# A change to a kernel

A Trainium2 kernel in Tile for eight cores. Each change is traced through the code before it is run; then its result is given, and at the end why.

## The inputs

From the reference program:

~~~python
kernel_name = 'mk_early_fusion_d1_tok_img1024_r4_8d2848'
~~~

The reference program's inputs, by name, type and shape, before any split over the cores:

~~~text
x: bfloat16 [16, 3, 96, 96]
txt: bfloat16 [16, 128, 256]
L0_tok_W: bfloat16 [768, 256]
L0_tok_b: bfloat16 [256]
L0_tok_cls_token: bfloat16 [1, 1, 256]
L0_attn_W_qkv: bfloat16 [768, 256]
L0_attn_W_o: bfloat16 [256, 256]
L0_ffn_router_w: bfloat16 [256, 8]
L0_ffn_w1: bfloat16 [8, 256, 1024]
L0_ffn_b1: bfloat16 [8, 1024]
L0_ffn_w2: bfloat16 [8, 1024, 256]
L0_ffn_b2: bfloat16 [8, 256]
L0_ffn_gamma: bfloat16 [8, 256]
L0_ffn_beta: bfloat16 [8, 256]
~~~

## The kernel

This version passes the check below.

~~~python
import numpy as np
import ml_dtypes
import concourse.bass as bass
import concourse.tile as tile
from concourse import mybir
from concourse.libnrt import PhysicalAddress, get_fabric
from concourse.replica_groups import logical_to_physical_core_id
BF = mybir.dt.bfloat16
F32 = mybir.dt.float32
U32 = mybir.dt.uint32
ALU = mybir.AluOpType
ACTF = mybir.ActivationFunctionType
AX = mybir.AxisListType
D = 256
NT = 357
H = 16
NEG = -1.0e30
E = 8
C = 128
def input_shard_spec():
    ax = ("core_a", "core_b", "hbm")
    return {"x": (ax, None, None, None), "txt": (ax, None, None)}
def _tables():
    bf = ml_dtypes.bfloat16
    ident = np.eye(128)
    upper = np.triu(np.ones((128, 128)), 1)
    ones = np.ones((128, 128))
    iota1 = np.tile(np.arange(1, 129)[None, :], (128, 1))
    p = np.arange(128)
    negt = np.where(p[:, None] > p[None, :], NEG, 0.0)
    negi = np.where((p[:, None] % 64) > np.arange(64)[None, :], NEG, 0.0)
    ind = np.zeros((128, 128))
    for b in range(2):
        ind[0, 64 * b + 1 : 64 * b + 37] = 1
        ind[1, 64 * b] = 1
    pos = np.zeros(NT)
    for b in range(2):
        pos[b * 128 : (b + 1) * 128] = 37 + np.arange(128)
        pos[256 + 64 * b : 256 + 64 * b + 37] = np.arange(37)
    dd = p % 16
    freq = 10000.0 ** ((dd // 2 * 2) / 16.0)
    ang = pos[None, :] / freq[:, None]
    sgn = np.where(dd % 2 == 0, -1.0, 1.0)[:, None]
    cosT = np.cos(ang)
    sinT = np.sin(ang) * sgn
    blob0 = np.concatenate([ident, ind], axis=1).astype(bf)
    iota2 = np.repeat(iota1, 2, axis=1)
    blob = np.concatenate([cosT, sinT, negt, negi, upper, ones, iota2], axis=1).astype(bf)
    iota8 = np.tile(np.arange(8)[None, None, :], (128, 3, 1)).astype(np.float64)
    for r in list(range(37, 64)) + list(range(101, 128)):
        iota8[r, 2, :] = -1
    pm = np.stack([((p // 16) % 2 == 0), ((p // 16) % 2 == 1)], axis=1).astype(np.float64)
    f32 = np.concatenate([pm, iota8.reshape(128, 24), ident], axis=1).astype(np.float32)
    return blob0, blob, f32
def kernel(tc, ins, outs):
    nc = tc.nc
    out = outs[0]
    blob0_np, blob_np, f32_np = _tables()
    blob0_d = nc.inline_tensor(blob0_np, name="cblob0")
    blob_d = nc.inline_tensor(blob_np, name="cblob")
    f32_d = nc.inline_tensor(f32_np, name="cf32")
    def after(later, earlier):
        tc.add_manual_dep(
            later.ins, earlier.ins.name,
            mybir.DependencyInfo(mybir.DependencyClass.NoSync, mybir.DependencyReason.DATA),
            reason="bank order",
        )
    with tc.tile_pool(name="cst", bufs=1) as cst, tc.tile_pool(name="wk", bufs=2) as wk, \
            tc.tile_pool(name="py", bufs=1, space=bass.MemoryType.PSUM) as py:
        pa_cm = tc.tile_pool(name="pa", bufs=1, space=bass.MemoryType.PSUM)
        pools = {"ps": pa_cm.__enter__()}
        def big(name):
            return pools["ps"].tile([128, 1024], F32, name=name, tag="big", bufs=2)
        def small(name, shape=(128, 512), dt=F32):
            return pools["ps"].tile(list(shape), dt, name=name, tag="small", bufs=2)
        Y = [py.tile([128, 512], F32, name=f"Y{b}", tag=f"y{b}", bufs=1) for b in range(2)]
        class Pin:
            def __init__(self, eng):
                self.eng = eng
            def __getattr__(self, name):
                f = getattr(self.eng, name)
                return lambda *a, **k: tc.keep_in_program_order(f(*a, **k))
        ve, ac, te, pl = Pin(nc.vector), Pin(nc.scalar), Pin(nc.tensor), Pin(nc.gpsimd)
        mm = te.matmul
        blob0 = cst.tile([128, 256], BF, name="blob0")
        blob = cst.tile([128, blob_np.shape[1]], BF, name="blob")
        f32c = cst.tile([128, f32_np.shape[1]], F32, name="f32c")
        ident = blob0[:, 0:128]
        ind = blob0[0:2, 128:256]
        cosT = blob[:, 0:NT]
        sinT = blob[:, NT : 2 * NT]
        q0 = 2 * NT
        negt = blob[:, q0 : q0 + 128]
        negi = blob[:, q0 + 128 : q0 + 192]
        upper = blob[:, q0 + 192 : q0 + 320]
        ones = blob[:, q0 + 320 : q0 + 448]
        iota2 = blob[:, q0 + 448 : q0 + 704].rearrange("p (c two) -> p c two", two=2)
        pm = f32c[:, 0:2]
        i8 = f32c[:, 2:26].rearrange("p (t e) -> p t e", e=8)
        identf = f32c[:, 26:154]
        wz = cst.tile([128, 256], BF, name="wz")
        nc.vector.memset(wz[:], 0.0)
        def warm(n, start=False):
            for _ in range(n):
                mm(Y[1][:, 288:512], lhsT=wz[:, 0:128], rhs=wz[:, 0:224], start=start, stop=True, skip_group_check=True)
        warm(1, True)
        warm(15)
        X = cst.tile([48, 2, 1024], BF, name="X")
        Wt = cst.tile([48, 16, 256], BF, name="Wt")
        txt = cst.tile([128, 2, 256], BF, name="txt")
        bc = cst.tile([2, 256], BF, name="bc")
        wq = cst.tile([128, 6, 256], BF, name="wq")
        wo = cst.tile([128, 2, 256], BF, name="wo")
        mhalf = cst.tile([128, 2], F32, name="mhalf")
        pl.memset(mhalf[:, 0:1], -0.5)
        pl.memset(mhalf[:, 1:2], float(np.e))
        ve.memset(X[:, :, 0:16], 0.0)
        ve.memset(X[:, :, 592:1024], 0.0)
        xin = ins["x"]
        def load_x(eng, c, b):
            eng.dma_start(
                X[c * 16 : c * 16 + 16, b, 16:592].rearrange("i (hp w) -> i hp w", w=96),
                xin[b, c].rearrange("(hp i) w -> i hp w", i=16),
            )
        nc.scalar.dma_start(txt[:], ins["txt"].rearrange("b t d -> t b d"))
        nc.scalar.dma_start(wq[:], ins["L0_attn_W_qkv"].rearrange("(j p) i -> p j i", p=128))
        nc.sync.dma_start(blob0[:], blob0_d[:, :])
        for b in range(2):
            for c in range(3):
                load_x(nc.sync, c, b)
            if b == 0:
                nc.sync.dma_start(Wt[:], ins["L0_tok_W"].rearrange("(p j) e -> p j e", j=16))
        tc.keep_in_program_order(nc.scalar.preload_act_table(ACTF.Exp))
        nc.gpsimd.dma_start(blob[:], blob_d[:, :])
        nc.gpsimd.dma_start(f32c[:], f32_d[:, :])
        nc.sync.dma_start(bc[0:1, :], ins["L0_tok_b"].rearrange("(o e) -> o e", o=1))
        nc.sync.dma_start(bc[1:2, :], ins["L0_tok_cls_token"].rearrange("a b e -> (a b) e"))
        nc.sync.dma_start(wo[:], ins["L0_attn_W_o"].rearrange("(j p) i -> p j i", p=128))
        rwb = cst.tile([128, 2, 8], BF, name="rwb")
        nc.sync.dma_start(rwb[:], ins["L0_ffn_router_w"].rearrange("(k p) e -> p k e", p=128))
        b1r = cst.tile([64, 128], BF, name="b1r")
        nc.sync.dma_start(b1r[:], ins["L0_ffn_b1"].rearrange("e (j p) -> (e j) p", p=128))
        b2 = cst.tile([8, 256], BF, name="b2")
        nc.sync.dma_start(b2[:], ins["L0_ffn_b2"][:, :])
        def stats(src, eps, nm):
            st = wk.tile([128, 6], F32, name="st" + nm, tag="st", bufs=6)
            mv = wk.tile([128, 2], F32, name="mv" + nm, tag="mv", bufs=6)
            ve.bn_stats(st[:], src)
            ve.bn_aggr(mv[:], st[:])
            return mv
        def rstd(dst, mv, eps):
            veps = wk.tile([128, 1], F32, name="ve", tag="ve", bufs=6)
            ve.tensor_scalar(veps[:], mv[:, 1:2], eps, None, ALU.add)
            pl.tensor_tensor(dst, veps[:], mhalf[:, 0:1], ALU.pow)
        XT = cst.tile([128, 2, 384], BF, name="XT")
        xns = {}
        def ln1_stats(src):
            rs = wk.tile([128, 1], F32, name="rs1", tag="rs", bufs=6)
            mv = stats(src, 1e-5, "1")
            rstd(rs[:], mv, 1e-5)
            return mv, rs
        def ln1_apply(t, src, st):
            mv, rs = st
            xn = wk.tile([128, 256], BF, name="xn", tag="xn", bufs=3)
            ve.tensor_scalar(xn[:], src, mv[:, 0:1], rs[:], ALU.subtract, ALU.mult)
            xns[t] = xn
        def ln1_transpose(t, copy=None):
            pt = small("pxt", (128, 1024), BF)
            for kb in range(2):
                te.transpose(pt[:, kb * 128 : (kb + 1) * 128], xns[t][:, kb * 128 : (kb + 1) * 128], ident)
            (copy or ac.copy)(XT[:, :, t * 128 : (t + 1) * 128], pt[:, 0:256].rearrange("p (k t) -> p k t", k=2))
        Kr = cst.tile([128, 2, NT], BF, name="Kr")
        Qe = cst.tile([128, 2, NT], BF, name="Qe")
        Qo = cst.tile([128, 2, NT], BF, name="Qo")
        Qs = (Qe, Qo)
        def vproj(t, dsts, copy=None, pv=None):
            pv = small("pv") if pv is None else pv
            for kb in range(2):
                mm(pv[:, 0:256], lhsT=XT[:, kb, t * 128 : (t + 1) * 128], rhs=WT[:, kb, 512:768],
                   start=(kb == 0), stop=(kb == 1))
            for dst, lo, hi in dsts:
                (copy or ac.copy)(dst, pv[lo:hi, 0:256].rearrange("p (h d) -> p h d", d=16))
        def qk_mm(pq, lo, n, isq):
            jb = 0 if isq else 2
            for w, W in enumerate((WT, WS)):
                for j in range(2):
                    for kb in range(2):
                        mm(pq[:, w, j, :], lhsT=W[:, kb, (jb + j) * 128 : (jb + j + 1) * 128],
                           rhs=XT[:, kb, lo : lo + n], start=(kb == 0), stop=(kb == 1))
            return pq
        def rope_copy(pqv, n):
            cp = wk.tile([128, 2, 2, 256], BF, name="tcp", tag="tcp", bufs=2)
            for w in (1, 0):
                ac.copy(cp[:, w, :, 0:n], pqv[:, w, :, 0:n])
            return cp
        def rope_mult(src, lo, n, eng):
            ta = wk.tile([128, 2, 256], BF, name="ta", tag="ta", bufs=2)
            tb = wk.tile([128, 2, 256], BF, name="tb", tag="tb", bufs=2)
            cs = cosT[:, lo : lo + n].unsqueeze(1).to_broadcast([128, 2, n])
            sn = sinT[:, lo : lo + n].unsqueeze(1).to_broadcast([128, 2, n])
            eng.tensor_tensor(tb[:, :, 0:n], src[:, 1, :, 0:n], sn, ALU.mult)
            ve.tensor_tensor(ta[:, :, 0:n], src[:, 0, :, 0:n], cs, ALU.mult)
            return ta, tb
        def rope_sum(tt, n):
            ta, tb = tt
            qr = wk.tile([128, 2, 256], BF, name="qr", tag="qr", bufs=2)
            ve.tensor_tensor(qr[:, :, 0:n], ta[:, :, 0:n], tb[:, :, 0:n], ALU.add)
            return qr
        def rope_split(qr, lo, n):
            for par in range(2):
                ve.tensor_scalar(Qs[par][:, :, lo : lo + n], qr[:, :, 0:n], pm[:, par : par + 1], None, ALU.mult)
        def rope_add(tt, lo, n, isq):
            if isq:
                rope_split(rope_sum(tt, n), lo, n)
            else:
                ta, tb = tt
                ve.tensor_tensor(Kr[:, :, lo : lo + n], ta[:, :, 0:n], tb[:, :, 0:n], ALU.add)
        def raw_transpose(hv):
            tt = wk.tile([128, 256], BF, name="tt", tag="tt", bufs=4)
            pt = small("ptt", (128, 1024), BF)
            for kb in range(2):
                te.transpose(pt[:, kb * 128 : (kb + 1) * 128], hv[:, kb * 128 : (kb + 1) * 128], ident)
            return tt, pt
        WT = cst.tile([128, 2, 768], BF, name="WT")
        WS = cst.tile([128, 2, 512], BF, name="WS")
        WoT = cst.tile([128, 2, 256], BF, name="WoT")
        stat = [ln1_stats(txt[:, t, :]) for t in range(2)]
        V = cst.tile([128, 2, H, 17], BF, name="V")
        V2 = cst.tile([128, 2, H, 17], BF, name="V2")
        PII = cst.tile([128, H, 64], BF, name="PII")
        pl.memset(V[:, :, :, 16:17], 1.0)
        pl.memset(V2[:], 0.0)
        for b in range(2):
            pl.memset(V2[64 * b : 64 * b + 37, b, :, 16:17], 1.0)
        pl.memset(PII[:], 1.0)
        beta = cst.tile([128, 256], BF, name="beta")
        pl.memset(beta[:], 0.0)
        gam = cst.tile([128, 8, 256], BF, name="gam")
        w1s, w2s = [], []
        for e in range(E):
            w1 = cst.tile([128, 2, 1024], BF, name=f"w1_{e}")
            nc.sync.dma_start(w1[:], ins["L0_ffn_w1"][e].rearrange("(k p) f -> p k f", p=128))
            w2 = cst.tile([128, 8, 256], BF, name=f"w2_{e}")
            nc.sync.dma_start(w2[:], ins["L0_ffn_w2"][e].rearrange("(j p) d -> p j d", p=128))
            w1s.append(w1)
            w2s.append(w2)
            if e == 1:
                nc.sync.dma_start(beta[0:8, :], ins["L0_ffn_beta"][:, :])
                nc.sync.dma_start(
                    gam[:].rearrange("p e d -> p (e d)"),
                    ins["L0_ffn_gamma"].rearrange("e d -> (e d)").partition_broadcast(128),
                )
        TT = [[], [], []]
        raw = [raw_transpose(txt[:, t, :]) for t in range(2)]
        for t in range(2):
            ln1_apply(t, txt[:, t, :], stat[t])
            TT[t].append(raw[t][0])
            ve.tensor_copy(raw[t][0][:], raw[t][1][:, 0:256])
        warm(4)
        pwt = big("pwt")
        pts = [pwt[:, kb * 512 : kb * 512 + 512].bitcast(BF) for kb in range(2)]
        for kb in range(2):
            for j in range(6):
                te.transpose(pts[kb][:, j * 128 : (j + 1) * 128], wq[:, j, kb * 128 : (kb + 1) * 128], ident)
        ln1_transpose(0)
        ln1_transpose(1)
        warm(4)
        ve.tensor_copy(WT[:, 1, 0:512], pts[1][:, 0:512])
        ac.copy(WT[:, 0, 0:512], pts[0][:, 0:512])
        def swapped(kb):
            sv = WS[:, kb, :].rearrange("p (i two) -> p i two", two=2)
            pv = WT[:, kb, 0:512].rearrange("p (i two) -> p i two", two=2)
            ve.tensor_copy(sv[:, :, 0], pv[:, :, 1])
            ve.tensor_copy(sv[:, :, 1], pv[:, :, 0])
        swapped(1)
        swapped(0)
        ve.tensor_copy(WT[:, 1, 512:768], pts[1][:, 512:768])
        ac.copy(WT[:, 0, 512:768], pts[0][:, 512:768])
        qbuf = [big(f"pqk{i}") for i in range(2)]
        pk = qk_mm(qbuf[0][:].rearrange("p (w j n) -> p w j n", w=2, j=2), 0, 256, False)
        rk = rope_copy(pk, 256)
        pq = qk_mm(qbuf[1][:].rearrange("p (w j n) -> p w j n", w=2, j=2), 0, 256, True)
        rq = rope_copy(pq, 256)
        tk = rope_mult(rk, 0, 256, pl)
        pe = small("pe")
        Xv = X[:].rearrange("p b (t j) -> p b t j", j=16)
        for j in range(16):
            mm(pe[:, 0:256], lhsT=Xv[:, :, :, j], rhs=Wt[:, j, :], start=(j == 0), stop=False)
        mm(pe[:, 0:256], lhsT=ind, rhs=bc[:], start=False, stop=True)
        def hidx(g, kt, par):
            return kt * 8 + 2 * g + par
        order = [(g, kt, par) for g in range(4) for kt in range(2) for par in range(2)]
        PT = [cst.tile([128, H, 128], BF, name=f"PT{b}") for b in range(2)]
        PI = cst.tile([128, H, 128], BF, name="PI")
        def txt_mask(nm):
            sc = big(nm)
            for g2 in range(2):
                mm(sc[:, g2 * 512 : g2 * 512 + 512], lhsT=ident, rhs=negt.unsqueeze(1).to_broadcast([128, 4, 128]),
                   start=True, stop=False, skip_group_check=True)
            return sc
        def txt_score(b, gg, sc):
            for kt in range(2):
                for par in range(2):
                    for g2 in range(2):
                        g = gg * 2 + g2
                        o = g2 * 512 + (kt * 2 + par) * 128
                        mm(sc[:, o : o + 128],
                           lhsT=Kr[32 * g : 32 * g + 32, kt, b * 128 : b * 128 + 128],
                           rhs=Qs[par][32 * g : 32 * g + 32, kt, b * 128 : b * 128 + 128],
                           start=False, stop=True, tile_position=(32 * g, 0), skip_group_check=True)
            ac.activation(
                PT[b][:, gg * 8 : gg * 8 + 8, :].rearrange("p s q -> p (s q)"), sc[:], ACTF.Exp, scale=0.25)
        def av_txt(b):
            avv = Y[b][:, 0:272].rearrange("p (h d) -> p h d", d=17)
            for s, hh in enumerate(order):
                mm(avv[:, hidx(*hh), :], lhsT=PT[b][:, s, :], rhs=V[:, b, hidx(*hh), :],
                   start=(s == 0), stop=False, skip_group_check=True)
        def av_img(b, gg):
            avv = Y[b][:, 0:272].rearrange("p (h d) -> p h d", d=17)
            for s in range(gg * 8, gg * 8 + 8):
                mm(avv[:, hidx(*order[s]), :], lhsT=PI[0:101, s, :], rhs=V2[0:101, b, hidx(*order[s]), :],
                   start=False, stop=True, skip_group_check=True)
        def img_score(gg):
            sc = big("sc")
            for g2 in range(2):
                mm(sc[0:101, g2 * 512 : g2 * 512 + 148], lhsT=ident[:, 0:101],
                   rhs=negi[:, 0:37].unsqueeze(1).to_broadcast([128, 4, 37]),
                   start=True, stop=False, skip_group_check=True)
            for kt in range(2):
                for par in range(2):
                    for b in range(2):
                        m = 64 if b == 0 else 37
                        for g2 in range(2):
                            g = gg * 2 + g2
                            o = g2 * 512 + (kt * 2 + par) * 37
                            mm(sc[64 * b : 64 * b + m, o : o + 37],
                               lhsT=Kr[32 * g : 32 * g + 32, kt, 256 + 64 * b : 256 + 64 * b + m],
                               rhs=Qs[par][32 * g : 32 * g + 32, kt, 256 + 64 * b : 256 + 64 * b + 37],
                               start=False, stop=True, tile_position=(32 * g, 64 * b), skip_group_check=True)
            ac.activation(
                PII[0:101, gg * 8 : gg * 8 + 8, 0:37].rearrange("p (g s) q -> p g s q", g=2),
                sc[0:101, :].rearrange("p (g r) -> p g r", g=2)[:, :, 0:148].rearrange("p g (s q) -> p g s q", q=37),
                ACTF.Exp, scale=0.25)
        def cross_score(gg):
            sc = big("sc")
            for kt in range(2):
                for par in range(2):
                    for b in range(2):
                        m = 64 if b == 0 else 37
                        for g2 in range(2):
                            g = gg * 2 + g2
                            o = g2 * 512 + (kt * 2 + par) * 128
                            mm(sc[64 * b : 64 * b + m, o : o + 128],
                               lhsT=Kr[32 * g : 32 * g + 32, kt, 256 + 64 * b : 256 + 64 * b + m],
                               rhs=Qs[par][32 * g : 32 * g + 32, kt, b * 128 : b * 128 + 128],
                               start=True, stop=True, tile_position=(32 * g, 64 * b))
            ac.activation(
                PI[0:101, gg * 8 : gg * 8 + 8, :].rearrange("p s q -> p (s q)"), sc[0:101, :], ACTF.Exp, scale=0.25)
        bT = cst.tile([128, 80], F32, name="bT")
        b1T, b2T = bT[:, 0:64], bT[:, 64:80]
        rwc = cst.tile([128, 2, 8], F32, name="rwc")
        rws = cst.tile([128, 2, 2, 8], BF, name="rws")
        Wrf = cst.tile([128, 2, 8], F32, name="Wrf")
        Wrs = cst.tile([128, 2, 2, 8], BF, name="Wrs")
        h2s = cst.tile([128, 2, 256], BF, name="h2s")
        hsplit = [[txt[:, 0, :]], [txt[:, 1, :]], [h2s[:, 0, :], h2s[:, 1, :]]]
        def split(dh, dl, src):
            ve.tensor_copy(dh, src)
            ve.tensor_tensor(dl, src, dh, ALU.subtract)
        sc00 = txt_mask("sc00")
        tq = rope_mult(rq, 0, 256, ve)
        h2 = cst.tile([128, 256], F32, name="h2")
        qr = rope_sum(tq, 256)
        rope_add(tk, 0, 256, False)
        rope_split(qr, 0, 256)
        mv2e = stats(pe[:, 0:256], 1e-5, "1")
        ac.copy(h2[:], pe[:, 0:256])
        rs2e = wk.tile([128, 1], F32, name="rs1", tag="rs", bufs=6)
        rstd(rs2e[:], mv2e, 1e-5)
        stat2 = (mv2e, rs2e)
        for b in range(2):
            vproj(b, [(V[:, b, :, 0:16], 0, 128)], ve.tensor_copy, Y[b][:, 0:256])
        pr = small("prm")
        for kb in range(2):
            mm(pr[:, 0:8], lhsT=ones, rhs=rwb[:, kb, :], start=(kb == 0), stop=(kb == 1))
        sc01 = txt_mask("sc01")
        txt_score(0, 0, sc00)
        txt_score(0, 1, sc01)
        ln1_apply(2, h2[:], stat2)
        ln1_transpose(2, ve.tensor_copy)
        pim = [small(f"pqi{i}")[:, 0:404].rearrange("p (w j n) -> p w j n", w=2, j=2) for i in range(2)]
        for kb in range(2):
            ve.scalar_tensor_tensor(rwc[:, kb, :], pr[:, 0:8], -1.0 / 256, rwb[:, kb, :], ALU.mult, ALU.add)
        qk_mm(pim[0], 256, 101, False)
        qk_mm(pim[1], 256, 101, True)
        split(h2s[:, 0, :], h2s[:, 1, :], h2[:])
        sc10 = txt_mask("sc10")
        txt_score(1, 0, sc10)
        for i in range(2):
            rope_add(rope_mult(pim[i], 256, 101, ve), 256, 101, i == 1)
        sc11 = txt_mask("sc11")
        txt_score(1, 1, sc11)
        vproj(2, [(V2[64 * b : 64 * b + 37, b, :, 0:16], 64 * b, 64 * b + 37) for b in range(2)], ve.tensor_copy)
        pt = small("pwo", (128, 1024), BF)
        for kb in range(2):
            for j in range(2):
                te.transpose(
                    pt[:, kb * 256 + j * 128 : kb * 256 + (j + 1) * 128], wo[:, j, kb * 128 : (kb + 1) * 128], ident)
        te.transpose(pt[:, 512:576], b1r[:, :], ident[0:64, 0:64])
        for kb in range(2):
            te.transpose(pt[:, 576 + 8 * kb : 584 + 8 * kb], b2[:, kb * 128 : (kb + 1) * 128], ident[0:8, 0:8])
        img_score(0)
        img_score(1)
        split(rws[:, 0], rws[:, 1], rwc[:])
        ve.tensor_copy(WoT[:].rearrange("p k o -> p (k o)"), pt[:, 0:512])
        ve.tensor_copy(bT[:], pt[:, 512:592])
        cross_score(0)
        av_txt(0)
        cross_score(1)
        av = small("av")
        avv2 = av[:, 0:272].rearrange("p (h d) -> p h d", d=17)
        def av_image(avv2):
            for b in range(2):
                for s, hh in enumerate(order):
                    mm(avv2[64 * b : 64 * b + 64, hidx(*hh), :], lhsT=PII[0:101, s, :],
                       rhs=V2[0:101, b, hidx(*hh), :], start=True, stop=True)
        av_image(avv2)
        pw = small("pwr")
        for ob_ in range(2):
            for j in range(2):
                for s in range(2):
                    mm(pw[:, ob_ * 8 : ob_ * 8 + 8], lhsT=wo[:, j, ob_ * 128 : ob_ * 128 + 128], rhs=rws[:, s, j, :],
                       start=(j + s == 0), stop=(j + s == 2))
        ph2 = pw[:, 128:384].bitcast(BF)
        for k in range(2):
            for kb in range(2):
                te.transpose(ph2[:, (2 * k + kb) * 128 : (2 * k + kb + 1) * 128], h2s[:, k, kb * 128 : (kb + 1) * 128], ident)
        tt2 = cst.tile([128, 512], BF, name="tt2")
        TT[2] = [tt2[:, 0:256], tt2[:, 256:512]]
        OT = cst.tile([128, 2, 384], BF, name="OT")
        xbs = [cst.tile([128, 256], BF, name=f"xb{t}") for t in range(3)]
        rs2 = cst.tile([128, 3], F32, name="rs2")
        mb = cst.tile([128, 3, 8], BF, name="mb")
        oh = cst.tile([128, 2, 3, 8], BF, name="oh")
        dl = cst.tile([128, 3], F32, name="dl")
        pos1 = cst.tile([128, 3, 8], BF, name="pos1")
        G = cst.tile([128, 3, E // 2, C, 2], BF, name="G")
        mx = cst.tile([128, 3, 8], F32, name="mx")
        ix = cst.tile([128, 3, 8], U32, name="ix")
        seq = (0, 2, 1)
        ys = [Y[0][:, 0:256], Y[0][:, 256:512], Y[1][:, 0:256]]
        class Out:
            def __init__(self, t, avv, pl_, pot):
                self.t, self.avv = t, avv
                self.pot = pot.bitcast(BF)
                self.po, self.pl = ys[t], pl_
            def before(self):
                t = self.t
                todo = [(a[:, kb * 128 : kb * 128 + 128], rws[:, s, kb, :]) for a in TT[t] for s in range(2) for kb in range(2)]
                for k, (a, w) in enumerate(todo):
                    mm(self.pl, lhsT=a, rhs=w, start=(k == 0), stop=False, skip_group_check=True)
            def residual(self):
                for k, hv in enumerate(hsplit[self.t]):
                    mm(self.po, lhsT=ident, rhs=hv, start=(k == 0 and self.t != 1), stop=False, skip_group_check=True)
            def norm(self):
                rec = recs[:, self.t, :]
                ve.reciprocal(rec, self.avv[:, :, 16])
                ob = wk.tile([128, 256], BF, name="ob", tag="ob", bufs=3)
                ve.tensor_tensor(
                    ob[:].rearrange("p (h d) -> p h d", d=16), self.avv[:, :, 0:16],
                    rec.unsqueeze(2).to_broadcast([128, H, 16]), ALU.mult)
                self.ob = ob
            def transpose(self, copy):
                for kb in range(2):
                    te.transpose(self.pot[:, kb * 128 : (kb + 1) * 128], self.ob[:, kb * 128 : (kb + 1) * 128], ident)
                copy(OT[:, :, self.t * 128 : (self.t + 1) * 128], self.pot.rearrange("p (k t) -> p k t", k=2))
            def products(self):
                t = self.t
                for kb in range(2):
                    mm(self.po, lhsT=OT[:, kb, t * 128 : (t + 1) * 128], rhs=WoT[:, kb, :],
                       start=False, stop=False, skip_group_check=True)
                for s in range(2):
                    for kb in range(2):
                        mm(self.pl, lhsT=OT[:, kb, t * 128 : (t + 1) * 128], rhs=Wrs[:, s, kb, :],
                           start=False, stop=(s == 1 and kb == 1), skip_group_check=True)
            def stats(self):
                t = self.t
                st = wk.tile([128, 6], F32, name="st2", tag="st", bufs=6)
                ve.max(mx[:, t, :], self.pl)
                ve.bn_stats(st[:], self.po)
                ve.max_index(ix[:, t, :], mx[:, t, :], self.pl)
                ve.bn_aggr(mv2[:, t, :], st[:])
            def onehot(self, eng, lo, hi):
                eng.tensor_tensor(
                    G[:, self.t, lo:hi], iota2.unsqueeze(1).to_broadcast([128, hi - lo, C, 2]),
                    pos1[:, self.t, :].rearrange("p (e two) -> p e two", two=2)[:, lo:hi].unsqueeze(2)
                    .to_broadcast([128, hi - lo, C, 2]), ALU.is_equal)
            def ln_apply(self):
                t = self.t
                ve.tensor_scalar(xbs[t][:], self.po, mv2[:, t, 0:1], rs2[:, t : t + 1], ALU.subtract, ALU.mult)
            def ln_apply_act(self):
                t = self.t
                ac.activation(xbs[t][:], self.po, ACTF.Identity, bias=nb[:, t : t + 1], scale=rs2[:, t : t + 1])
        recs = cst.tile([128, 3, H], F32, name="recs")
        mv2 = cst.tile([128, 3, 2], F32, name="mv2")
        nb = cst.tile([128, 3], F32, name="nb")
        veps2 = cst.tile([128, 3], F32, name="veps2")
        def rstd2(t):
            ve.tensor_scalar(veps2[:, t : t + 1], mv2[:, t, 1:2], 1e-5, None, ALU.add)
            pl.tensor_tensor(rs2[:, t : t + 1], veps2[:, t : t + 1], mhalf[:, 0:1], ALU.pow)
        def onehots(lo, hi):
            ts = slice(lo, hi)
            for k in range(2):
                ve.tensor_tensor(
                    oh[:, k, ts, :], i8[:, ts, :], ix[:, ts, k : k + 1].to_broadcast([128, hi - lo, 8]), ALU.is_equal)
            ve.tensor_tensor(mb[:, ts, :], oh[:, 0, ts, :], oh[:, 1, ts, :], ALU.add)
        def shift(t):
            pl.tensor_scalar(nb[:, t : t + 1], mv2[:, t, 0:1], rs2[:, t : t + 1], -1.0, ALU.mult, ALU.mult)
        def count(t, pp):
            before = seq[: seq.index(t)]
            for k, u in enumerate(before):
                mm(pp[:, t, :], lhsT=ones, rhs=mb[:, u, :], start=(k == 0), stop=False)
            mm(pp[:, t, :], lhsT=upper, rhs=mb[:, t, :], start=(not before), stop=True)
        def place(lo, hi):
            ve.scalar_tensor_tensor(pos1[:, lo:hi, :], pp[:, lo:hi, :], 1.0, mb[:, lo:hi, :], ALU.add, ALU.mult)
        def avt(b):
            return Y[b][:, 0:272].rearrange("p (h d) -> p h d", d=17)
        def av_rest(gg):
            for s in range(8 * gg, 8 * gg + 8):
                mm(avt(1)[:, hidx(*order[s]), :], lhsT=PT[1][:, s, :], rhs=V[:, 1, hidx(*order[s]), :],
                   start=(s == 0), stop=(gg == 1), skip_group_check=True)
        X2 = small("X2")
        X0 = big("X0")
        X1 = big("X1")
        A2 = Out(2, avv2, X2[:, 384:392], av[:, 384:512])
        A0 = Out(0, avt(0), X0[:, 384:392], X0[:, 512:640])
        A1 = Out(1, avt(1), X1[:, 384:392], X1[:, 512:640])
        pp = X0[:, 640:664].rearrange("p (t e) -> p t e", e=8)
        def warm2(n):
            for _ in range(n):
                mm(av[:, 0:256], lhsT=wz[:, 0:128], rhs=wz[:, 0:256], start=True, stop=True)
        A2.norm()
        ve.tensor_copy(Wrf[:].rearrange("p k e -> p (k e)"), pw[:, 0:16])
        ac.copy(tt2[:], ph2)
        split(Wrs[:, 0], Wrs[:, 1], Wrf[:])
        av_rest(0)
        av_rest(1)
        av_img(0, 0)
        av_img(0, 1)
        A2.transpose(ac.copy)
        A0.norm()
        av_img(1, 0)
        av_img(1, 1)
        A1.norm()
        A0.before()
        A0.transpose(ac.copy)
        A2.before()
        A0.residual()
        A1.residual()
        A1.before()
        A1.transpose(ac.copy)
        tc.keep_in_program_order(nc.scalar.preload_act_table(ACTF.Gelu))
        A0.products()
        A0.stats()
        rstd2(0)
        shift(0)
        A2.residual()
        A2.products()
        A2.stats()
        rstd2(2)
        shift(2)
        A1.products()
        A1.stats()
        warm2(9)
        rstd2(1)
        shift(1)
        onehots(0, 3)
        count(0, pp)
        count(2, pp)
        count(1, pp)
        warm2(4)
        place(0, 3)
        for a in (A0, A2, A1):
            a.onehot(ve, 0, 1)
        A0.ln_apply_act()
        A2.ln_apply()
        A1.ln_apply_act()
        for a in (A0, A2, A1):
            a.onehot(ve, 1, 2)
        GT = cst.tile([128, E, 384], BF, name="GT")
        ex = cst.tile([128, 3], F32, name="ex")
        g12 = cst.tile([128, 2, 3], F32, name="g12")
        gt0 = cst.tile([128, 3, 8], F32, name="gt0")
        gt1 = cst.tile([128, 3, 8], F32, name="gt1")
        gb = cst.tile([128, 3, 8], BF, name="gb")
        def gates_exp():
            pl.tensor_tensor(dl[:], mx[:, :, 1], mx[:, :, 0], ALU.subtract)
            pl.tensor_tensor(dl[:], dl[:], rs2[:], ALU.mult)
            pl.tensor_tensor(ex[:], mhalf[:, 1:2].to_broadcast([128, 3]), dl[:], ALU.pow)
        def gates():
            ve.tensor_scalar(g12[:, 0, :], ex[:], 1.0, None, ALU.add)
            ve.reciprocal(g12[:, 0, :], g12[:, 0, :])
            ve.tensor_tensor(g12[:, 1, :], ex[:], g12[:, 0, :], ALU.mult)
            for k, gk in enumerate((gt0, gt1)):
                pl.tensor_tensor(
                    gk[:], oh[:, k], g12[:, k, :].unsqueeze(2).to_broadcast([128, 3, 8]), ALU.mult)
            pl.tensor_tensor(gb[:], gt0[:], gt1[:], ALU.add)
        gates_exp()
        XG = cst.tile([128, 2, E * C], BF, name="XG")
        XB = cst.tile([128, 2, E * C], BF, name="XB")
        def biased(e):
            for kb in range(2):
                ve.tensor_scalar(XB[:, kb, e * C : (e + 1) * C], XG[:, kb, e * C : (e + 1) * C],
                                 b2T[:, 8 * kb + e : 8 * kb + e + 1], None, ALU.add)
        def gather(ch):
            for kb in range(2):
                px = small("px")
                for n, t in enumerate(seq):
                    mm(px[:, 0:256], lhsT=xbs[t][:, kb * 128 : (kb + 1) * 128],
                       rhs=G[:, t, ch, :, :].rearrange("p c e -> p (c e)"), start=(n == 0), stop=(n == 2))
                dst = XG[:, kb, 2 * ch * C : 2 * (ch + 1) * C].rearrange("p (two c) -> p two c", two=2)
                srcv = px[:, 0:256].rearrange("p (c two) -> p two c", two=2)
                if ch == 0 and kb == 0:
                    ac.copy(dst, srcv)
                else:
                    ve.tensor_copy(dst, srcv)
        pa_cm.__exit__(None, None, None)
        pm_cm = tc.tile_pool(name="pm", bufs=1, space=bass.MemoryType.PSUM, reuse_waits="tile")
        pools["ps"] = pm_cm.__enter__()
        gather(0)
        gates()
        for a in (A0, A2, A1):
            a.onehot(ve, 2, 4)
        gs = cst.tile([128, 8], F32, name="gs")
        gT = cst.tile([128, 3, 128], BF, name="gT")
        pl.memset(gT[:], 0.0)
        def y_init():
            pt = small("pgt", (128, 1024), BF)
            for t in range(3):
                te.transpose(pt[0:8, t * 128 : (t + 1) * 128], gb[:, t, :], ident)
            ve.tensor_copy(gT[0:8].rearrange("p t q -> p (t q)"), pt[0:8, 0:384])
            for t in range(3):
                mm(ys[t], lhsT=gT[:, t, :], rhs=beta[:], start=False, stop=False, skip_group_check=True)
        def slots(e):
            pt = small("pgt2", (128, 1024), BF)
            for t in range(3):
                te.transpose(pt[:, t * 128 : (t + 1) * 128], G[:, t, e // 2, :, e % 2], ident)
            ve.tensor_copy(GT[:, e, :], pt[:, 0:384])
        def gate_slots():
            pg = small("pg")
            last = None
            for e in range(E):
                for n, t in enumerate(seq):
                    i = mm(pg[:, e : e + 1], lhsT=G[:, t, e // 2, :, e % 2], rhs=gb[:, t, e : e + 1], start=(n == 0), stop=(n == 2))
                    if last is not None:
                        after(i, last)
                    last = i
            ve.tensor_copy(gs[:], pg[:, 0:8])
        hTs, eos = {}, {}
        def up(e):
            hT = wk.tile([128, 8, C], BF, name="hT", tag="hT", bufs=2)
            halves = []
            for h in range(2):
                ph = pools["ps"].tile([128, 512], F32, name="ph", tag="ph", bufs=2)
                for kb in range(2):
                    for j in range(4):
                        jj = 4 * h + j
                        mm(ph[:, j * 128 : (j + 1) * 128], lhsT=w1s[e][:, kb, jj * 128 : (jj + 1) * 128],
                           rhs=XG[:, kb, e * C : (e + 1) * C], start=(kb == 0 and j == 0), stop=(kb == 1),
                           skip_group_check=True)
                halves.append(ph)
            for h in range(2):
                for j in range(4):
                    jj = 4 * h + j
                    ac.activation(hT[:, jj, :], halves[h][:, j * 128 : (j + 1) * 128], ACTF.Gelu,
                                  bias=b1T[:, e * 8 + jj : e * 8 + jj + 1])
            hTs[e] = hT
        def down(e, ahead=True):
            po = pools["ps"].tile([128, 512], F32, name="po2", tag="po", bufs=2)
            hT = hTs[e]
            for kb in range(2):
                mm(po[:, kb * 128 : (kb + 1) * 128], lhsT=XB[:, kb, e * C : (e + 1) * C], rhs=ident,
                   start=(kb == 0), stop=False, skip_group_check=True)
            for j in range(8):
                mm(po[:, 0:256], lhsT=hT[:, j, :], rhs=w2s[e][:, j, :], start=False, stop=(j == 7),
                   skip_group_check=True)
            mv = stats(po[:, 0:256], 1e-6, "3")
            rs = wk.tile([128, 1], F32, name="rs3", tag="rs", bufs=6)
            rstd(rs[:], mv, 1e-6)
            tmp = wk.tile([128, 256], F32, name="tmp", tag="tmp", bufs=2)
            ve.scalar_tensor_tensor(tmp[:], po[:, 0:256], mv[:, 0:1], gam[:, e, :], ALU.subtract, ALU.mult)
            if ahead and e + 2 < E:
                biased(e + 2)
            eo = wk.tile([128, 256], BF, name="eo", tag="eo", bufs=2)
            ve.tensor_scalar(eo[:], tmp[:], rs[:], gs[:, e : e + 1], ALU.mult, ALU.mult)
            eos[e] = eo
        def combine(e):
            for t in range(3):
                mm(ys[t], lhsT=GT[:, e, t * 128 : (t + 1) * 128], rhs=eos[e][:],
                   start=False, stop=(e == E - 1), skip_group_check=True)
        okz = cst.tile([128, 3 * H], BF, name="okz")
        okh = cst.tile([128, 3 * H], BF, name="okh")
        over = cst.tile([128, 56], F32, name="over")
        worst = cst.tile([128, 1], F32, name="worst")
        flag = cst.tile([128, 1], mybir.dt.int32, name="flag")
        redo = []
        def unsafe_terms():
            rf = recs[:].rearrange("p t h -> p (t h)")
            pl.tensor_scalar(okz[:], rf, 1.0e-25, None, ALU.is_gt)
            pl.tensor_scalar(okh[:], rf, 1.0e25, None, ALU.is_lt)
            pl.tensor_tensor(okz[:], okz[:], okh[:], ALU.mult)
        def unsafe_flag():
            pf = small("pf")
            mm(pf[:, 0:48], lhsT=ones, rhs=okz[:], start=True, stop=True)
            for n, t in enumerate(seq):
                mm(pf[:, 48:56], lhsT=ones, rhs=mb[:, t, :], start=(n == 0), stop=(n == 2))
            ve.tensor_scalar(over[:, 0:48], pf[:, 0:48], 127.5, None, ALU.is_lt)
            ve.tensor_scalar(over[:, 48:56], pf[:, 48:56], C + 0.5, None, ALU.is_gt)
            ve.tensor_reduce(worst[:], over[:], AX.X, ALU.max)
            ve.tensor_copy(flag[:], worst[:])
        def load_flag():
            ET = mybir.EngineType
            loads, (v,) = nc.values_load_multi_w_load_instructions(
                flag[0:1, 0:1], engines=[ET.PE, ET.Activation, ET.DVE, ET.Pool], min_val=0, max_val=1,
                skip_runtime_bounds_check_because="the flag is the maximum of comparison results, 0 or 1",
            )
            for i in loads:
                tc.keep_in_program_order(i)
            redo.append(v)
        up(0)
        gate_slots()
        gather(1)
        biased(0)
        biased(1)
        up(1)
        y_init()
        slots(0)
        gather(2)
        down(0)
        for e in range(2, E):
            up(e)
            slots(e - 1)
            down(e - 1)
            combine(e - 2)
            if e == 4:
                gather(3)
                unsafe_terms()
            if e == 5:
                unsafe_flag()
            if e == 6:
                load_flag()
        slots(E - 1)
        down(E - 1)
        combine(E - 2)
        combine(E - 1)
        S32 = cst.tile([128, 2, 165], F32, name="S32")
        P16 = cst.tile([128, 2, 165], BF, name="P16")
        m2 = cst.tile([128, 2], F32, name="m2")
        posf = cst.tile([128, 3, 8], F32, name="posf")
        def softmax_rows(n, w, sc, sv):
            ve.tensor_reduce(m2[0:n, :], sc, AX.X, ALU.max)
            ve.tensor_tensor(sv, sc, m2[0:n, :].unsqueeze(2).to_broadcast([n, 2, w]), ALU.subtract)
            ac.activation(P16[0:n, :, 0:w], sv, ACTF.Exp, scale=0.25)
        def robust():
            pool = pools["ps"]
            pl.memset(PI[:], 0.0)
            pl.memset(PII[:], 1.0)
            for s in range(0, H, 2):
                heads = [order[s], order[s + 1]]
                for b in range(2):
                    sc = small("sr")[:, 0:330].rearrange("p (u k) -> p u k", u=2)
                    mm(sc[:, :, 0:128], lhsT=negt, rhs=ident.unsqueeze(1).to_broadcast([128, 2, 128]),
                       start=True, stop=False, skip_group_check=True)
                    for u, (g, kt, par) in enumerate(heads):
                        q = Qs[par][32 * g : 32 * g + 32, kt, b * 128 : b * 128 + 128]
                        for lo, k0, n in ((0, b * 128, 128), (128, 256 + 64 * b, 37)):
                            mm(sc[:, u, lo : lo + n], lhsT=q, rhs=Kr[32 * g : 32 * g + 32, kt, k0 : k0 + n],
                               start=False, stop=True, tile_position=(32 * g, 0), skip_group_check=True)
                    softmax_rows(128, 165, sc, S32[:])
                    pt = pool.tile([128, 512], F32, name="ptr", tag="ph", bufs=2)
                    for u in range(2):
                        mm(pt[:, u * 128 : (u + 1) * 128], lhsT=P16[:, u, 0:128], rhs=ident, start=True, stop=True)
                    ve.tensor_copy(PT[b][:, s : s + 2, :].rearrange("p s q -> p (s q)"), pt[:, 0:256])
                    pt = pool.tile([128, 512], F32, name="ptr", tag="ph", bufs=2)
                    for u in range(2):
                        mm(pt[64 * b : 64 * b + 37, u * 128 : (u + 1) * 128], lhsT=P16[:, u, 128:165], rhs=ident,
                           start=True, stop=True)
                    ve.tensor_copy(PI[64 * b : 64 * b + 37, s : s + 2, :].rearrange("p s q -> p (s q)"),
                                   pt[64 * b : 64 * b + 37, 0:256])
                    sc = small("si")[0:37, 0:74].rearrange("p (u k) -> p u k", u=2)
                    mm(sc, lhsT=negt[:, 0:37], rhs=ident[:, 0:37].unsqueeze(1).to_broadcast([128, 2, 37]),
                       start=True, stop=False, skip_group_check=True)
                    for u, (g, kt, par) in enumerate(heads):
                        cs = slice(256 + 64 * b, 256 + 64 * b + 37)
                        mm(sc[:, u, :], lhsT=Qs[par][32 * g : 32 * g + 32, kt, cs],
                           rhs=Kr[32 * g : 32 * g + 32, kt, cs], start=False, stop=True,
                           tile_position=(32 * g, 0), skip_group_check=True)
                    softmax_rows(37, 37, sc, S32[0:37, :, 0:37])
                    pt = pool.tile([128, 512], F32, name="ptr", tag="ph", bufs=2)
                    for u in range(2):
                        mm(pt[64 * b : 64 * b + 37, u * 37 : u * 37 + 37], lhsT=P16[0:37, u, 0:37], rhs=ident[0:37, 0:37],
                           start=True, stop=True)
                    ve.tensor_copy(PII[64 * b : 64 * b + 37, s : s + 2, 0:37],
                                   pt[64 * b : 64 * b + 37, 0:74].rearrange("p (u q) -> p u q", u=2))
            av_txt(0)
            av_img(0, 0)
            av_img(0, 1)
            av_rest(0)
            av_rest(1)
            av_img(1, 0)
            av_img(1, 1)
            pa2 = pool.tile([128, 512], F32, name="pa2", tag="po", bufs=2)
            a2 = pa2[:, 0:272].rearrange("p (h d) -> p h d", d=17)
            av_image(a2)
            tiles = {}
            for t in seq:
                pp_ = pool.tile([128, 512], F32, name="pr2", tag="ph", bufs=2)
                pl_ = small("pl2")[:, 0:8]
                A = Out(t, a2 if t == 2 else avt(t), pl_, pp_[:, 0:128])
                tiles[t] = A
                A.norm()
                A.transpose(ve.tensor_copy)
            for t in seq:
                A = tiles[t]
                A.pl = small("pl2")[:, 0:8]
                A.before()
                A.residual()
                A.products()
                A.stats()
                rstd2(t)
            onehots(0, 3)
            pq = small("pq")[:, 0:24].rearrange("p (t e) -> p t e", e=8)
            for t in seq:
                count(t, pq)
            ve.scalar_tensor_tensor(posf[:], pq, 1.0, mb[:], ALU.add, ALU.mult)
            for t in seq:
                tiles[t].ln_apply()
            gates_exp()
            gates()
            y_init()
            for r in range(-(-NT // C)):
                ve.tensor_scalar(pos1[:], posf[:], -float(C * r), None, ALU.add)
                for t in seq:
                    tiles[t].onehot(ve, 0, 4)
                for ch in range(E // 2):
                    gather(ch)
                gate_slots()
                for e in range(E):
                    biased(e)
                    up(e)
                    slots(e)
                    down(e, ahead=False)
                    combine(e)
        with tc.If(redo[0] != 0, preferred_fallthrough_block=False):
            robust()
        fin = [cst.tile([128, 256], BF, name=f"fin{t}") for t in range(3)]
        ac.copy(fin[0][:], ys[0])
        ac.copy(fin[1][:], ys[1])
        ve.tensor_copy(fin[2][:], ys[2])
        pm_cm.__exit__(None, None, None)
        recv = [cst.tile([128, 8, 256], BF, name=f"recv{t}") for t in range(3)]
        ov = out.rearrange("(r b) t d -> t r b d", b=2)
        def store(eng, t, src, r0, r1):
            if t < 2:
                eng.dma_start(ov[37:165, r0:r1, t, :], src)
            else:
                for b in range(2):
                    (eng, nc.scalar)[b].dma_start(ov[0:37, r0:r1, b, :], src[64 * b : 64 * b + 37])
        with tc.collective(replica_groups=[list(range(8))], shared_outs=[r[:] for r in recv], sems=3) as cc:
            sems = cc.sems
            SP, POOL = mybir.EngineType.SP, mybir.EngineType.Pool
            for arm in tc.SwitchCoreId([POOL, SP, mybir.EngineType.Activation], n=128):
                me = arm.logical % 8
                base = arm.logical - me
                pas = [
                    PhysicalAddress.from_phys(logical_to_physical_core_id(base + r), node_id=arm.pa.node_id)
                    for r in range(8)
                ]
                p0 = pas[0]
                fab = get_fabric()
                mk = [fab.get_dma_mask(a.rid, int(a.se_id), p0.rid, int(p0.se_id)) for a in pas]
                if me != 0:
                    for t in TS:
                        cc.remote_dma(
                            recv[t][:, me], fin[t][:],
                            remote_sem=sems[t], pid=p0.pnc, routing_id=p0.rid, dma_engine_mask=mk[me],
                        )
                else:
                    cc.wait_entry_barrier(synchronizes=[r[:] for r in recv])
                    for t in TS:
                        store(nc.sync, t, fin[t][:].unsqueeze(1), 0, 1)
                    for t in TS:
                        cc.wait_inc(sems[t], sum(bin(m).count("1") for m in mk[1:]), acquire=[recv[t][:]])
                        store(nc.sync, t, recv[t][:, 1:8], 1, 8)
TS = (0, 1, 2)
~~~

## The check

Each version is built for the chip and then run in the instruction-level simulator with its race detector on. The run must end, and the outputs must be finite and agree with the reference within bounds. A version can fail by a data race, a semaphore race, a deadlock, NaN or inf, wrong values, a read of memory that it has not written, or a refusal by the build. The simulator fills memory that was never written with NaN and refuses most reads of bytes that still belong to an earlier tile. Tile gives a tile its slot at its first write; tiles of one tag take their slots in the order in which the code first writes them, while other ready work may be reordered; a deadlock over slots is found when the kernel is built. The race detector takes semaphore waits and drains, with what follows from them, as order. Queue order serves between TensorE's matmuls and transposes, except in the row-tile case below; on another engine it does not order a compute instruction's write after an earlier compute instruction's read, whatever the distance. It also counts as data races, when nothing orders them, two engines on one PSUM bank and 32-partition quadrant, reads included; two matmuls from different row tiles of one tiling mode into one bank and quadrant; and two Pool instructions in which different Q7 cores both read or both write the same 16 partitions, the cores being counted from each operand's start partition. A wait on an engine's compute instruction covers its earlier compute instructions. Most reads of SBUF or PSUM bytes last written under another tensor's name are refused, padding included.

## Change 1, to the kernel above

~~~diff
--- before.py
+++ after.py
@@ -309,7 +309,7 @@
                            rhs=Qs[par][32 * g : 32 * g + 32, kt, b * 128 : b * 128 + 128],
                            start=False, stop=True, tile_position=(32 * g, 0), skip_group_check=True)
             ac.activation(
-                PT[b][:, gg * 8 : gg * 8 + 8, :].rearrange("p s q -> p (s q)"), sc[:], ACTF.Exp, scale=0.25)
+                PT[b][:, gg * 8 : gg * 8 + 8, :].rearrange("p s q -> p (s q)"), sc[:], ACTF.Exp, scale=400.0)
         def av_txt(b):
             avv = Y[b][:, 0:272].rearrange("p (h d) -> p h d", d=17)
             for s, hh in enumerate(order):
@@ -340,7 +340,7 @@
             ac.activation(
                 PII[0:101, gg * 8 : gg * 8 + 8, 0:37].rearrange("p (g s) q -> p g s q", g=2),
                 sc[0:101, :].rearrange("p (g r) -> p g r", g=2)[:, :, 0:148].rearrange("p g (s q) -> p g s q", q=37),
-                ACTF.Exp, scale=0.25)
+                ACTF.Exp, scale=400.0)
         def cross_score(gg):
             sc = big("sc")
             for kt in range(2):
@@ -355,7 +355,7 @@
                                rhs=Qs[par][32 * g : 32 * g + 32, kt, b * 128 : b * 128 + 128],
                                start=True, stop=True, tile_position=(32 * g, 64 * b))
             ac.activation(
-                PI[0:101, gg * 8 : gg * 8 + 8, :].rearrange("p s q -> p (s q)"), sc[0:101, :], ACTF.Exp, scale=0.25)
+                PI[0:101, gg * 8 : gg * 8 + 8, :].rearrange("p s q -> p (s q)"), sc[0:101, :], ACTF.Exp, scale=400.0)
         bT = cst.tile([128, 80], F32, name="bT")
         b1T, b2T = bT[:, 0:64], bT[:, 64:80]
         rwc = cst.tile([128, 2, 8], F32, name="rwc")
~~~

### Trace

1. Hunk 1: in `txt_score`, the Exp that writes `PT[b]` from the PSUM tag `big` changes `scale=0.25` to `scale=400.0`. Hunk 2: the same change in `img_score`, writing `PII[0:101]`. Hunk 3: the same change in `cross_score`, writing `PI[0:101]`. No shape, slot, semaphore or bank changes. `softmax_rows` keeps `scale=0.25`.

2. Legality and masks. ACTIVATE computes `func(scale * in + bias)`, and an immediate scale is an ordinary operand. A masked score of -1e30 becomes -4e32, which is finite in fp32, and its Exp is 0.

3. Magnitudes. A raw score above about 0.22 gives an argument above 88, so Exp becomes inf; scores come from 16-wide dot products of normalised rows, so many overflow. Do inf and NaN then spread? Yes: in `av_img` an inf in `PI` meets the zeros of `V2`, giving NaN, and `Y[0]`, `Y[1]`, `recs`, `xbs`, `ys` are spoiled. The first answer therefore cannot stand by itself.

4. Is that noticed? `unsafe_terms` writes `okz` as `rf > 1.0e-25` and `okh` as `rf < 1.0e25`. A sum of inf gives reciprocal 0, failing the first; a sum of 0 gives inf, failing the second; a NaN fails a comparison. `okz` holds only 0 or 1, so `pf` is finite. One bad partition makes a column at most 127, and `127 < 127.5` gives 1. `worst` is 1, `flag` is 1, and `load_flag` at e=6 hands it to four engines. `tc.If(redo[0] != 0)` enters `robust()`.

5. Can NaN break control before then? `mx` and `ix` may be garbage, yet `ix` is only compared with `i8`, never used as an address. `mb` and `G` stay 0/1-like. Counts may be odd, but they can only raise the flag. What `max_index` returns on NaN the Trainium skill does not say.

6. Does `robust()` rewrite every spoiled buffer? `pl.memset(PI[:], 0.0)` and `pl.memset(PII[:], 1.0)` come first. Trips s=0, 2, ..., 14 with b=0, 1 write `PT[b][:, s:s+2]`, `PI[64b:64b+37]` and `PII[64b:64b+37, .., 0:37]`, so all 16 heads are covered. `Kr`, `Qs`, `V`, `V2` come from projections and never saw Exp. Scores are shifted by `m2`, so arguments are at most 0.

7. Robust score banks. The mask matmul on `sc[:, :, 0:128]` has `start=True`; columns 128 to 164 have clear bits and are overwritten. For s=0 the heads are (0,0,0) and (0,0,1); for s=14 both have g=3, so each tile uses one 32-row position. The next reuse of a `small` slot waits for its DVE readers.

8. Does NaN survive in PSUM? `av_txt(0)` starts at s=0, which by the Trainium skill's PSUM page clears the bits of the whole bank on the written quadrants; later heads overwrite, and `av_img` adds. `av_rest(0)` does likewise for `Y[1]`. In order 0, 2, 1, `A0.residual` clears bank Y0 and `A2.residual` bank Y1; t=1 has no start, finds Y0's bits clear at 256:512, and overwrites. Columns 256:272 were set by the attention group, but A0's start cleared them again. All `norm` reads precede, in the first loop.

9. Routing again: `onehots`, `count` into `pq`, `posf`, `ln_apply`, `gates_exp`, `gates`, `y_init` rewrite `mb`, `xbs`, `ex`, `gb`, `gT`. For r=0, 1, 2, `pos1 = posf - 128*r`; a position of 357 lands on 101 at r=2, and a value above 128 matches no `iota2`. Each token is added once. `XG`, `XB`, `gs`, `GT` and `eo` are rewritten before each `combine`. The `fin` copies come after the branch.

10. The remaining question is whether non-finite intermediates alone end the run. The stated requirement is finite outputs; the printed lines cannot settle a stricter stop.

11. Weighing: the riskiest new access is the fast path's inf and NaN in `PT`, `PI` and `Y`, closed by `okz` feeding `flag` and by the `start=True` rewrites in `robust()`. The change drives the fallback, which keeps 0.25 and recomputes everything. A pass is forecast, with a stop on a non-finite intermediate as the main alternative.

Verdict before the run: it passes the check (chance of passing: 62 in 100).

### Result

The version produced NaN or inf.

~~~text
concourse.bass_interp.WorkerFailure: Worker process crashed during simulation: 1 (exit code 1), 2 (exit code 1), 3 (exit code 1), 4 (exit code 1), 5 (exit code 1), 6 (exit code 1), 7 (exit code 1), 8 (exit code 1)
Worker 1 raised bass_rust.NonfiniteError: dt.float32@sc00_336_set:[[1024, 128], [1, 1024]]_acted has 11483 nonfinite elements, 8.760833740234375%
(The other workers' errors are in this exception's `raised`, and on stderr.)
~~~

## Trying a fix

Step 3 finds this overflow and step 10 leaves its stop open: `sc00`, shape [128, 1024], has 11483 non-finite Exp results of 131072, 8.76 percent. A repair can bound scores in `txt_score`, `img_score` and `cross_score` before Exp, yet keep 400.0 and leave sums extreme enough for `okz`.

~~~diff
--- before.py
+++ after.py
@@ -309,4 +309,5 @@
                            rhs=Qs[par][32 * g : 32 * g + 32, kt, b * 128 : b * 128 + 128],
                            start=False, stop=True, tile_position=(32 * g, 0), skip_group_check=True)
+            ve.tensor_scalar(sc[:], sc[:], 0.2, -0.2, ALU.min, ALU.max)
             ac.activation(
                 PT[b][:, gg * 8 : gg * 8 + 8, :].rearrange("p s q -> p (s q)"), sc[:], ACTF.Exp, scale=400.0)
@@ -338,4 +339,6 @@
                                rhs=Qs[par][32 * g : 32 * g + 32, kt, 256 + 64 * b : 256 + 64 * b + 37],
                                start=False, stop=True, tile_position=(32 * g, 64 * b), skip_group_check=True)
+            scv = sc[0:101, :].rearrange("p (g r) -> p g r", g=2)[:, :, 0:148]
+            ve.tensor_scalar(scv, scv, 0.2, -0.2, ALU.min, ALU.max)
             ac.activation(
                 PII[0:101, gg * 8 : gg * 8 + 8, 0:37].rearrange("p (g s) q -> p g s q", g=2),
@@ -355,4 +358,5 @@
                                rhs=Qs[par][32 * g : 32 * g + 32, kt, b * 128 : b * 128 + 128],
                                start=True, stop=True, tile_position=(32 * g, 64 * b))
+            ve.tensor_scalar(sc[0:101, :], sc[0:101, :], 0.2, -0.2, ALU.min, ALU.max)
             ac.activation(
                 PI[0:101, gg * 8 : gg * 8 + 8, :].rearrange("p s q -> p (s q)"), sc[0:101, :], ACTF.Exp, scale=400.0)
~~~

Exp arguments now lie in -80 to 80, so results span about 1.8e-35 to 5.5e34, and sums and reciprocals stay finite. A clamped high score gives a reciprocal below 1.0e-25, so the flag still sends the core into `robust()`, which recomputes at 0.25. The in-place vector writes touch only written PSUM columns and follow program order. The main risk is a fault in the fallback that the early stop hid. Chance of passing: 77 in 100.

The patched version passed the check.

The run confirms that bounding the scores clears the stop and that the checked outputs agree; the patched version was not run on a chip. It cures the fault. It gives up the inf and NaN that the change sent towards the flag, adds a vector pass before each Exp, and lifts masked entries from 0 to about 1.8e-35. No hunk was tested alone.

## Why change 1 failed

The deciding rule comes from the check, which lists "NaN or inf" as a failure by itself. The simulator applies it here to the result of the Exp, not only to the outputs, so it stops long before `unsafe_terms`, `load_flag` or `tc.If(redo[0] != 0` can act. Before the change `scale=0.25` protected these lines: a raw score would have had to exceed about 355.

On a chip only the checker objects: the inf would run on, and the printed fallback recomputes the answer with `scale=0.25` (not run).

The trace in hindsight. Step 10 went wrong. It left open whether "non-finite intermediates alone end the run" and spoke of finite outputs as the stated requirement, though the check also lists "NaN or inf" as a failure by itself. Step 11 then ranked the stop as the alternative to a pass.

Steps 4 to 9 followed a recovery that the simulation of the failing version never reached. That the passing kernel carries a guard did not show that the simulator tolerates what the guard detects. In the patched version every intermediate that the guard reads is meant to be finite, and the sums are still extreme enough to trip it.

One smaller point. Step 5 left open what `max_index` returns on NaN, but `ix` enters only `is_equal`, so the counts stay finite and can only raise `flag`, as that step says.

When a change raises the scale of an Exp, compare the largest argument, scale and bias included, with about 88.7 at that instruction; a later flag and fallback does not help under a check that stops on a non-finite Exp result.
